# A change to a kernel

A Trainium2 kernel in raw Bass. Each change is traced through the code before it is run; then its result is given, and at the end why.

## The inputs

From the reference program:

~~~python
kernel_name = 'mk_xattn_seq_d4_seqx_r4_3a11d9'
~~~

The reference program's inputs, by name, type and shape:

~~~text
x: float32 [8, 112, 512]
ctx_1024: float32 [8, 375, 256]
pos_1xS: int32 [1, 112]
mask_BxS_ik0: int32 [8, 112]
mask_BxS2_bk0: bool [8, 375]
L0_xattn_ln_in_w: float32 [512]
L0_xattn_ln_post_attn_w: float32 [512]
L0_xattn_ln_post_cross_w: float32 [512]
L0_xattn_v_qkv: float32 [512, 1536]
L0_xattn_l_qkv: float32 [512, 1536]
L0_xattn_v_dense: float32 [512, 512]
L0_xattn_l_dense: float32 [512, 512]
L0_xattn_cq_w: float32 [512, 256]
L0_xattn_ckv_w: float32 [256, 512]
L0_xattn_cdense_w: float32 [256, 512]
L0_xattn_v_gate: float32 [512, 1376]
L0_xattn_v_up: float32 [512, 1376]
L0_xattn_v_down: float32 [1376, 512]
L0_xattn_l_gate: float32 [512, 1376]
L0_xattn_l_up: float32 [512, 1376]
L0_xattn_l_down: float32 [1376, 512]
L1_xattn_ln_q_g: float32 [512]
L1_xattn_ln_q_b: float32 [512]
L1_xattn_Wq: float32 [512, 1024]
L1_xattn_Wkv: float32 [256, 2048]
L1_xattn_Wo: float32 [1024, 512]
L1_xattn_attn_gate: float32 [1]
L1_xattn_ln_ff_g: float32 [512]
L1_xattn_ln_ff_b: float32 [512]
L1_xattn_W1: float32 [512, 2048]
L1_xattn_W2: float32 [2048, 512]
L1_xattn_ff_gate: float32 [1]
L2_xattn_W_mem: float32 [512, 256]
L2_xattn_W_gate: float32 [512, 1024]
L2_xattn_b_gate: float32 [512]
L2_xattn_norm_w: float32 [512]
L3_xattn_ln_q_g: float32 [512]
L3_xattn_ln_q_b: float32 [512]
L3_xattn_Wq: float32 [512, 1024]
L3_xattn_Wkv: float32 [256, 2048]
L3_xattn_Wo: float32 [1024, 512]
L3_xattn_attn_gate: float32 [1]
L3_xattn_ln_ff_g: float32 [512]
L3_xattn_ln_ff_b: float32 [512]
L3_xattn_W1: float32 [512, 2048]
L3_xattn_W2: float32 [2048, 512]
L3_xattn_ff_gate: float32 [1]
~~~

## The kernel

This version passes the check below. Parts that the changes do not touch are left out, as marked.

~~~python
from contextlib import ExitStack
import concourse.bass as bass
from concourse import mybir
F32 = mybir.dt.float32
F32R = mybir.dt.float32r
U8 = mybir.dt.uint8
I32 = mybir.dt.int32
ALU = mybir.AluOpType
ACT = mybir.ActivationFunctionType
AX_X = mybir.AxisListType.X
P = 128
SCRATCH = 1024
B, S, D = 8, 112, 512
T = B * S
HALF = T // 2
BPH = B // 2
KD = D // P
S2, CC, KEYS = 375, 256, 125
KC = CC // P
CH = S2 // KEYS
NH = 16
ITILES = 11
INNER = 1024
FF = 2048
BLOCKS = 8
SLOT = BLOCKS * P
RAW_RING = 3
RING = 4
BIG = 3.4028234663852886e38
LAG = 2
NPROB = 4
POOL = 3
STORED = [("qk", 8), ("v", 4), ("dense", 4), ("kv0", 1), ("cq", 1), ("cdense", 1), ("gu", 22), ("down", 11),
          ("kv1", 4), ("Wq1", 4), ("Wo1", 4), ("kv3", 4), ("ff1", 16), ("mem", 1), ("memT", 1), ("gate", 4),
          ("Wq3", 4), ("Wo3", 4), ("ff3", 16)]
STORED0 = {}
N_STORED = 0
for _name, _n in STORED:
    STORED0[_name] = N_STORED
    N_STORED += _n
PLAIN = {"mem", "memT", "gate"}
ETILES = 2 * ITILES
def mlp_chunks():
    out = []
    for i in range(ETILES):
        out.append(("gu", i))
        if i % 2:
            out.append(("down", i // 2))
    return out
def uses(name):
    n = dict(STORED)[name]
    if name == "gu":
        return [(half, m, c) for half in range(2) for m, c in mlp_chunks()]
    if name in ("ff1", "ff3", "gate"):
        return [(half, name, c) for half in range(2) for c in range(n)]
    return [(0, name, c) for c in range(n)]
def batches(kind, *bs):
    return [(0, kind, b) for b in bs]
def per_batch(L):
    return [u for b in range(2, B) for u in ((0, f"ctx{L}", b), (0, f"q{L}", b))]
def with_kv1(chunks):
    out = list(chunks)
    for c, u in enumerate(uses("kv1")):
        out.insert(out.index((1, "gu", 4 + 4 * c)), u)
    return out
WORK = (uses("qk") + batches("mself", 0, 1) + uses("v") + uses("dense") + batches("ctx0", 0, 1) +
        batches("mself", *range(2, B)) + uses("kv0") + uses("cq") + batches("mcross", 0, 1) +
        [u for b in range(2, B) for u in ((0, "ctx0", b), (0, "mcross", b))] + uses("cdense") + with_kv1(uses("gu")) +
        batches("ctx1", 0, 1) + uses("Wq1") + batches("q1", 0, 1) + uses("Wo1") + per_batch(1) + uses("kv3") +
        uses("ff1") + uses("mem") + uses("memT") + uses("gate") +
        batches("ctx3", 0, 1) + uses("Wq3") + batches("q3", 0, 1) + uses("Wo3") + per_batch(3) + uses("ff3"))
MASKINGS = ("mself", "mcross")
USES = [u for u in WORK if u[1] not in ("q1", "q3") + MASKINGS]
USES_OF = {name: uses(name) for name in ("kv0", "kv1", "kv3")}
USE_NO = {u: n for n, u in enumerate(USES)}
SPLITS = [u for u in WORK if u[1] not in PLAIN and u[1] not in MASKINGS]
SPLIT_NO = {u: n for n, u in enumerate(SPLITS)}
RING_USES = [u for u in SPLITS if u[1][:2] not in ("kv", "ct", "q1", "q3")]
RING_NO = {u: n for n, u in enumerate(RING_USES)}
VECS = ["L0_xattn_ln_in_w", "L0_xattn_ln_post_cross_w", "L0_xattn_ln_post_attn_w",
        "L1_xattn_ln_q_g", "L1_xattn_ln_q_b", "L1_xattn_ln_ff_g", "L1_xattn_ln_ff_b",
        "L2_xattn_norm_w", "L2_xattn_b_gate",
        "L3_xattn_ln_q_g", "L3_xattn_ln_q_b", "L3_xattn_ln_ff_g", "L3_xattn_ln_ff_b"]
C_ID, C_MEAN, C_ROT, C_COS, C_SIN, C_CAUSAL, C_POS, C_EVEN, C_ODD, C_H4, C_H8, C_END = (
    0, 128, 256, 384, 512, 640, 752, 753, 754, 755, 759, 767)
NORMS = [("rms", "L0_xattn_ln_in_w", None, 1e-6), ("rms", "L0_xattn_ln_post_cross_w", None, 1e-6),
         ("rms", "L0_xattn_ln_post_attn_w", None, 1e-6),
         ("ln", "L1_xattn_ln_q_g", "L1_xattn_ln_q_b", 1e-5), ("ln", "L1_xattn_ln_ff_g", "L1_xattn_ln_ff_b", 1e-5),
         ("rms", "L2_xattn_norm_w", None, 1e-6),
         ("ln", "L3_xattn_ln_q_g", "L3_xattn_ln_q_b", 1e-5), ("ln", "L3_xattn_ln_ff_g", "L3_xattn_ln_ff_b", 1e-5)]
class PoolPlan:
    def __init__(self):
        self.n = 0
        self.count = {"act": 0, "dve": 0}
        self.tiles = {}
        self.order = []
    def add(self, key, who):
        self.count[who] += 1
        self.tiles[key] = (self.n, who, self.count[who])
        self.order.append((who, self.count[who]))
        self.n += 1
        return self.n - 1
class Attention:
    def __init__(self, name, nh, nk, group, pvgroup, mask, k_heads, v_heads, sem):
        self.name, self.nh, self.nk, self.group, self.pvgroup, self.mask = name, nh, nk, group, pvgroup, mask
        self.chunks = 1 if nk <= P else CH
        self.kw = nk // self.chunks
        self.steps = B * nh
        self.k_heads, self.v_heads = k_heads, v_heads
        self.pvlag = LAG + group + 1
        self.scored = sem(name + "_scored")
        self.maxed = sem(name + "_maxed")
# ... lines 113 to 115 left out
        self.turned = sem(name + "_turned")
        self.probs_out = sem(name + "_probs_out")
        self.summed = sem(name + "_summed")
        self.out = sem(name + "_out")
        self.k_high = sem(name + "_k_high")
        self.mask_in = [sem(f"{name}_mask_in{i}") for i in range(2)]
        self.masked = sem(name + "_masked")
def build(nc, xT, ctxF, ctxK, kmask, tt, ttT, pos, walls, vecs, gates, consts, outT):
    ctx = ExitStack()
    with ctx:
        place = [SCRATCH + 128]
        def at(name, shape, dt, offset):
            return nc.alloc_sbuf_tensor_at(name, shape, dt, offset=offset)
        def sb(name, shape, dt=F32):
            size = 1 if dt == U8 else 4
            for d in shape[1:]:
                size *= d
            offset = place[0]
            place[0] += -(-size // 32) * 32
            return at(name, shape, dt, offset)
        def sem(name):
            return ctx.enter_context(nc.semaphore(name))
        raw = sb("raw", [P, RAW_RING, SLOT])
        wh = sb("wh", [P, RING, SLOT], F32R)
        wl = sb("wl", [P, RING, SLOT], F32R)
        o_h = place[0]
        kvwh = sb("kvwh", [P, 2 * FF], F32R)
        o_v = place[0]
        kvwl = sb("kvwl", [P, 2 * FF], F32R)
        qm = at("qm", [P, 2, KD, 4, S], F32, o_h)
        qmx = at("qmx", [P, 2, 2, KC, 8, S], F32R, o_h)
        vself = at("vself", [P, 2 * FF], F32, o_v)
        x = sb("x", [P, KD, T])
        o_f = place[0]
        nh_ = sb("nh", [P, KD, T], F32R)
        nl_ = sb("nl", [P, KD, T], F32R)
        ol8 = at("ol8", [P, INNER // P, T], F32R, o_f)
        fused = at("fused", [P, KD, T], F32, o_f)
        o_q = place[0]
        q1 = sb("q1", [P, INNER // P, T])
        qT = at("qT", [P, KD, T], F32, o_q)
        kT = at("kT", [P, KD, T], F32, o_q + 4 * KD * T)
        qch = at("qch", [P, KC, T], F32R, o_q)
        qcl = at("qcl", [P, KC, T], F32R, o_q + 4 * KC * T)
        kv0h = at("kv0h", [P, KC * 2 * CC], F32R, o_q + 8 * KC * T)
        kv0l = at("kv0l", [P, KC * 2 * CC], F32R, o_q + 8 * KC * T + 8 * KC * CC)
        oh8 = at("oh8", [P, INNER // P, T], F32R, o_q)
        hw = at("hw", [P, KC, T], F32, o_q)
        pc = at("pc", [P, KC, T], F32, o_q + 4 * KC * T)
        mc = at("mc", [P, KD, T], F32, o_q + 8 * KC * T)
        o_k = place[0]
        kh = sb("kh", [P, 2, 376], F32R)
        kl = sb("kl", [P, 2, 376], F32R)
        v1 = sb("v1", [P, 2, CH, 2 * P])
        ctxt = at("ctxt", [P, 4, CH * CC], F32, o_k)
        place[0] = max(place[0], o_k + 4 * 4 * CH * CC)
        o_c = place[0]
        ctxh = sb("ctxh", [P, 2, KC, 376], F32R)
        ctxl = sb("ctxl", [P, 2, KC, 376], F32R)
        ctxb = at("ctxb", [P, 2, KC, 376], F32, o_c)
        mask8 = sb("mask8", [S, 2, S2], U8)
        maskf = sb("maskf", [S, 2, S2])
        vm = sb("vm", [P, B, S])
        vml = sb("vml", [P, B, S])
        vmT = sb("vmT", [S, 2, B])
        o_s = place[0]
        scr = sb("scr", [P, 4, HALF])
        xc = sb("xc", [P, KD, HALF])
        qs = at("qs", [P, 2, 2, INNER // P, S], F32R, o_s)
        sq = sb("sq", [P, 2, HALF])
        total = sb("total", [P, HALF])
        std = sb("std", [P, HALF])
        rstd = sb("rstd", [P, HALF])
        cst = sb("cst", [P, C_END])
        vec = sb("vec", [P, len(VECS), KD])
        cosT = sb("cosT", [P, S])
        sinT = sb("sinT", [P, S])
        gate_in = sb("gate_in", [P, 4])
        gate_t = sb("gate_t", [P, 4])
        pick = sb("pick", [P, S])
        nmin = sb("nmin", [S, NPROB])
        rsum = sb("rsum", [S, NPROB])
        rinv = sb("rinv", [S, NPROB])
        eps = sb("eps", [P, 2])
        o_a = place[0]
        masked_t = sb("masked_t", [S, 2, S2])
        probs_t = sb("probs_t", [S, NPROB, S2])
        probsT_t = sb("probsT_t", [P, 2, 4 * S])
        hid_h = at("hid_h", [P, 2, HALF], F32R, o_a)
        hid_l = at("hid_l", [P, 2, HALF], F32R, o_a + 8 * HALF)
        vtmp = at("vtmp", [S, 2, D], F32, o_a)
        assert place[0] <= 229344, place[0]
        vS = vself[0:S, :].rearrange("p (b d) -> p b d", b=B)
        masked_s = [masked_t[:, i, :] for i in range(2)]
        probs = [probs_t[:, i, :] for i in range(NPROB)]
        probsT = [probsT_t[:, i, :] for i in range(2)]
        psum = ctx.enter_context(nc.psum_tensor("psum", [P, 8, 512], F32))
        def pool_bank(n):
            return psum[:, n % POOL, :]
        def s_bank(s):
            return psum[0:S, 3 + s % 2, :]
        def t_bank(g):
            return psum[:, 5 + g % 2, :]
        pv_bank = psum[:, 7, :]
        ident = cst[:, C_ID:C_ID + P]
        mean_w = cst[:, C_MEAN:C_MEAN + P]
        rot_w = cst[:, C_ROT:C_ROT + P]
        causal = cst[0:S, C_CAUSAL:C_CAUSAL + S]
        raw_in = [sem(f"raw_in{i}") for i in range(RAW_RING)]
        split_h = sem("split_h")
        split_l = sem("split_l")
        acc_step = sem("acc_step")
        acc_used = sem("acc_used")
        hid_done = sem("hid_done")
        hid_high = sem("hid_high")
        hid_low = sem("hid_low")
        nraw = sem("nraw")
        nhigh = sem("nhigh")
        raw_qk = sem("raw_qk")
        tile_ready = sem("tile_ready")
        emptied = {"act": sem("emptied_act"), "dve": sem("emptied_dve")}
        x_in = sem("x_in")
        cst_in = sem("cst_in")
        vec_in = sem("vec_in")
        tt_in = sem("tt_in")
        ttT_in = sem("ttT_in")
        laid_out = sem("laid_out")
        pad_done = sem("pad_done")
        q_high = sem("q_high")
        vmT_done = sem("vmT_done")
        pos_in = sem("pos_in")
        gate_in_s = sem("gate_in_s")
        gate_done = sem("gate_done")
        eps_done = sem("eps_done")
        onehot_done = sem("onehot_done")
        rope_done = sem("rope_done")
        fused_done = sem("fused_done")
        chain = sem("chain")
        out_done = sem("out_done")
        ctx2_in = [sem(f"ctx2_in{i}") for i in range(2)]
        ctxt_in = [sem(f"ctxt_in{i}") for i in range(4)]
        sq_ready = sem("sq_ready")
        sq_used = sem("sq_used")
        summed_up = sem("summed_up")
        std_used = sem("std_used")
        normed = sem("normed")
        centred = sem("centred")
        att_self = Attention("self", NH, S, 4, 4, "causal", 0, 0, sem)
        att_c0 = Attention("cross0", NH, S2, 1, 8, None, 8, 16, sem)
        att_1 = Attention("cross1", NH, S2, 1, 2, "keys", 2, 4, sem)
        att_2 = Attention("memory", 1, S2, 1, 1, None, 0, 0, sem)
        att_3 = Attention("cross3", NH, S2, 1, 2, "keys", 2, 4, sem)
        ATT = {"0": att_c0, "1": att_1, "3": att_3}
        plan = PoolPlan()
        chunk_last = {}
        order = [(nn, half) for nn in range(5) for half in range(2)] + [
            (5, 0), (6, 0), (5, 1), (6, 1), (7, 0), (7, 1)]
        turn_of = {key: i for i, key in enumerate(order)}
        ln_turn = {key: i for i, key in enumerate([o for o in order if NORMS[o[0]][0] == "ln"])}
        split_turn = {key: i for i, key in enumerate([o for o in order if o[0] != 5])}
        def norm_done(eng, nn, half, k=KD - 1):
            eng.wait_ge(normed, turn_of[nn, half] * KD + k + 1)
        def tile_done(eng, key):
            _, who, count = plan.tiles[key]
            eng.wait_ge(emptied[who], count)
        def hcols(half):
            return slice(half * HALF, (half + 1) * HALF)
        def bcols(b):
            return slice(b * S, (b + 1) * S)
        def by_half(ms, mpc, hooks):
            seq = []
            for half in range(2):
                for m in range(ms):
                    seq.append(("tile", half, m, m // mpc))
                    seq += hooks.get((half, m), [])
            return seq
        def qk_order(hooks):
            seq = []
            for group in range(2):
                for half in range(2):
                    for m in range(4 * group, 4 * group + 4):
                        seq.append(("tile", half, m, m))
                        seq += hooks.get((group, half, m), [])
            return seq
        def parts(nn, half, **at_):
            out = {}
            for p, key in at_.items():
                out.setdefault(key, []).append(("norm", nn, half, p))
            return out
        def both(*hooks):
            out = {}
            for h in hooks:
                for key, v in h.items():
                    out[key] = out.get(key, []) + v
            return out
        SEQ = {
# ... lines 312 to 329 left out
        for name in SEQ:
            for it in SEQ[name]:
                if it[0] == "norm" and it[3] in "as":
                    what = {"a": "m", "s": "v"}[it[3]]
                    sums.append(({"m": "mean", "v": "var"}[what], it[1], it[2]))
                    sum_no[it[1], it[2], what] = len(sums)
        MLPS = ["mlp", "ff1", "ff3"]
        HIDDEN = {"mlp": ETILES, "ff1": 16, "ff3": 16}
        hid0 = {"mlp": 0, "ff1": 2 * ETILES, "ff3": 2 * ETILES + 32}
        def hid_no(name, half, m):
            return hid0[name] + half * HIDDEN[name] + m
        def mlp_out(name, half):
            return (MLPS.index(name) * 2 + half) * KD
        X_OF_NORM = {1: "dense", 2: "cdense", 3: "mlp", 4: "Wo1", 7: "Wo3"}
# ... lines 344 to 356 left out
        def norm_src(nn):
            return fused if nn == 5 else x
        RAW = [("qk",) + it[1:3] for it in SEQ["qk"] if it[0] == "tile"]
# ... lines 360 to 375 left out
        def _(pe):
            def begin_tile(key, who):
                n = plan.add(key, who)
                if n >= POOL:
                    w, count = plan.order[n - POOL]
                    pe.wait_ge(emptied[w], count)
                return n
            def product(out, pairs):
                for i, (lhsT, rhs) in enumerate(pairs):
                    last = nc.tensor.matmul(out, lhsT, rhs, start=(i == 0), stop=(i == len(pairs) - 1))
                return last
            def product3(out, quads, ready=None):
                n = len(quads)
                for i, (ah, al, bh, bl) in enumerate(quads):
                    if ready:
                        ready(i)
                    nc.tensor.matmul(out, ah, bh, start=(i == 0), stop=False)
                    nc.tensor.matmul(out, ah, bl, start=False, stop=False)
                    last = nc.tensor.matmul(out, al, bh, start=False, stop=(i == n - 1))
                return last
            def chunk(name, c, use=0):
                u = (use, name, c)
                if name in PLAIN:
                    n = USE_NO[u]
                    pe.wait_ge(raw_in[n % RAW_RING], 16 * (n // RAW_RING + 1))
                    return raw[:, n % RAW_RING, :]
                n = RING_NO[u]
                pe.wait_ge(split_l, SPLIT_NO[u] + 1)
                return wh[:, n % RING, :], wl[:, n % RING, :]
            def norm_part(nn, half, part):
                kind = NORMS[nn][0]
                if part == "m":
                    n = begin_tile(("mean", nn, half), "dve")
                    pe.wait_ge(summed_up, sum_no[nn, half, "m"])
                    nc.tensor.matmul(pool_bank(n)[:, 0:HALF], mean_w, total[:, :], start=True, stop=True)\
                        .then_inc(tile_ready, 1)
                elif part == "v":
                    n = begin_tile(("var", nn, half), "act")
                    pe.wait_ge(summed_up, sum_no[nn, half, "v"])
                    nc.tensor.matmul(pool_bank(n)[:, 0:HALF], mean_w, total[:, :], start=True, stop=True)\
                        .then_inc(tile_ready, 1)
            def stage(name, rhs_of, nblocks, who, mpc, ready=None, nn=None):
# ... lines 418 to 421 left out
                for j, it in enumerate(seq):
# ... lines 423 to 428 left out
                    first, seen = half not in seen, seen | {half}
                    if ready and (first or name in PLAIN):
                        ready(half, m)
                    for e in range(len(who)):
# ... lines 433 to 438 left out
                        else:
                            last = product3(out, [(w[0][:, blk[i]], w[1][:, blk[i]], *rhs_of(half, i))
                                                  for i in range(nblocks)],
                                            (lambda i, half=half: norm_done(pe, nn, half, i)) if nn is not None and first
                                            and e == 0 else None)
                        last.then_inc(tile_ready, 1)
                    if name == "qk" and True:
                        yield_qk(j)
                    if last_use[key(it)] == j:
                        chunk_last[(use, name, c)] = (tile_ready, plan.n)
            qk_seen = [0]
            def yield_qk(j):
                if qk_seen[0] >= 1:
                    rotate(qk_seen[0] - 1)
                qk_seen[0] += 1
            def mlp(name, nn):
                nt = HIDDEN[name]
                def down(half, i):
# ... lines 457 to 465 left out
                    w = chunk(u[1], u[2], u[0])
                    if i == 0 and mlp_out(name, half):
                        pe.wait_ge(acc_used, mlp_out(name, half))
                    pe.wait_ge(hid_low, g + 1)
# ... lines 470 to 480 left out
                for j, it in enumerate(items):
# ... lines 482 to 487 left out
                    for e in range(2 if name == "mlp" else 1):
                        n = begin_tile((name, half, m, e), ("act", "dve")[e])
                        blk = [slice((e * KD + k) * P, (e * KD + k + 1) * P) for k in range(KD)]
                        product3(pool_bank(n)[:, 0:HALF], [(w[0][:, blk[k]], w[1][:, blk[k]], *src[k])
                                                           for k in range(KD)],
                                 (lambda k, half=half: norm_done(pe, nn, half, k)) if m == 0 and e == 0 else None)\
                            .then_inc(tile_ready, 1)
                    if name == "mlp":
# ... lines 496 to 500 left out
            def project(a, kind, i, part):
                heads = a.k_heads if kind == "K" else a.v_heads
                b, g = i * heads // NH, i * heads % NH // heads
                width = CC if a is att_c0 else INNER
                L = a.name[-1]
                both_w = (kv0h, kv0l) if a is att_c0 else (kvwh, kvwl)
                w = [t[:, 0:KC * 2 * width].rearrange("p (k n) -> p k n", k=KC) for t in both_w]
                c = [ctxh[:, b % 2], ctxl[:, b % 2]]
                pe.wait_ge(split_l, SPLIT_NO[0, "ctx" + L, b] + 1)
                if i == 0:
                    pe.wait_ge(split_l, SPLIT_NO[USES_OF["kv" + L][-1]] + 1)
                n = begin_tile((a.name, kind, i, part), "dve" if kind == "K" else "act")
                if kind == "K":
                    cols = slice(g * P, (g + 1) * P)
                    last = product3(pool_bank(n)[:, 0:376], [(w[0][:, k, cols], w[1][:, k, cols], c[0][:, k, :], c[1][:, k, :])
                                                             for k in range(KC)])
                else:
                    cols = slice(width + g * 2 * P, width + (g + 1) * 2 * P)
                    for j in ((0, 1), (2,))[part]:
                        keys = slice(j * KEYS, (j + 1) * KEYS)
                        last = product3(pool_bank(n)[0:KEYS, j % 2 * 2 * P:(j % 2 + 1) * 2 * P],
                                        [(c[0][:, k, keys], c[1][:, k, keys], w[0][:, k, cols], w[1][:, k, cols])
                                         for k in range(KC)])
                last.then_inc(tile_ready, 1)
            def scores(a, s):
                b, h = s // a.nh, s % a.nh
                out = s_bank(s)[:, 0:a.nk]
                if a is att_self:
                    ops = [(qm[:, b % 2, h // 4, h % 4, :], kT[:, h // 4, bcols(b)])]
                elif a is att_c0:
                    q = [qmx[:, b % 2, i, h // 8, h % 8, :] for i in range(2)]
                    k = [t[:, s // 8 % 2, :] for t in (kh, kl)]
                    ops = [(*q, *k)]
                elif a is att_2:
                    ops = [(hw[:, k, bcols(b)], ctxb[:, b % 2, k, 0:S2]) for k in range(KC)]
                else:
                    r = slice(64 * (h % 2), 64 * (h % 2) + 64)
                    q = [qs[r, b % 2, i, h // 2, :] for i in range(2)]
                    k = [t[r, s // 2 % 2, :] for t in (kh, kl)]
                    ops = [(*q, *k)]
                if h == 0:
                    if a is att_self:
                        pe.wait_ge(rope_done, 16)
                        if b == 0:
                            tile_done(pe, ("vproj", B - 1, 1))
                        pe.wait_ge(laid_out, b + 1)
                    elif a is att_2:
                        pe.wait_ge(ctx2_in[b % 2], 16 * (b // 2 + 1))
                        tile_done(pe, ("mem", 1, 1))
                    elif a is att_c0:
                        pe.wait_ge(laid_out, B + b + 1)
                    else:
                        pe.wait_ge(split_l, SPLIT_NO[0, "q" + a.name[-1], b] + 1)
                if a.k_heads and s % a.k_heads == 0:
                    tile_done(pe, (a.name, "K", s // a.k_heads, 0))
                if s >= 2:
                    pe.wait_ge(a.maxed if a.mask else a.exped, s - 1)
                if a.k_heads:
                    product3(s_bank(s)[:, 0:376], ops).then_inc(a.scored, 1)
                else:
                    product(out, ops).then_inc(a.scored, 1)
            def turn(a, s):
                g = s // a.group
                pe.wait_ge(a.scaled, s + 1)
                if g >= 2 and s % a.group == 0:
                    pe.wait_ge(a.probs_out, g - 1)
                for c in range(a.chunks):
                    o = (s % a.group + c) * S
                    last = nc.tensor.transpose(t_bank(g)[0:a.kw, o:o + S],
                                               probs[s % NPROB][:, c * a.kw:(c + 1) * a.kw], ident[0:S, 0:S])
                last.then_inc(a.turned, 1)
            def weigh(a, s):
                b, h = s // a.nh, s % a.nh
                g = s // a.group
                pe.wait_ge(a.probs_out, g + 1)
                if a.v_heads and s % a.v_heads == 0:
                    tile_done(pe, (a.name, "V", s // a.v_heads, 1))
                if s % a.pvgroup == 0 and s >= a.pvgroup:
                    pe.wait_ge(a.out, s // a.pvgroup)
                pT = probsT[g % 2]
                if a is att_self:
                    last = nc.tensor.matmul(pv_bank[32 * (h % 4):32 * (h % 4) + 32, 0:S], vS[:, b, 32 * h:32 * h + 32],
                                            pT[0:S, (h % 4) * S:(h % 4 + 1) * S], start=True, stop=True)
                elif a is att_c0:
                    j = h // 2
                    o = 32 * (j % 4)
                    for c in range(CH):
                        last = nc.tensor.matmul(pv_bank[o:o + 32, h % 2 * S:(h % 2 + 1) * S], v1[0:KEYS, b % 2, c, 32 * j:32 * j + 32],
                                                pT[0:KEYS, c * S:(c + 1) * S], start=(c == 0), stop=(c == CH - 1))
                elif a is att_2:
                    pe.wait_ge(ctxt_in[b % 4], 16 * (b // 4 + 1))
                    for e in range(KC):
                        last = product(pv_bank[:, e * S:(e + 1) * S],
                                       [(ctxt[0:KEYS, b % 4, c * CC + e * P:c * CC + (e + 1) * P], pT[0:KEYS, c * S:(c + 1) * S])
                                        for c in range(CH)])
                else:
                    o, ov = 64 * (h % 2), 64 * (h % 4)
                    for c in range(CH):
                        last = nc.tensor.matmul(pv_bank[o:o + 64, 0:S], v1[0:KEYS, s // 4 % 2, c, ov:ov + 64],
                                                pT[0:KEYS, c * S:(c + 1) * S], start=(c == 0), stop=(c == CH - 1))
                last.then_inc(a.summed, 1)
            def attention(a):
                for s in range(a.steps + a.pvlag):
                    if s < a.steps:
                        scores(a, s)
                        for unit in projected(a, s):
                            project(a, *unit)
                    if 0 <= s - LAG < a.steps:
                        turn(a, s - LAG)
                    if s >= a.pvlag:
                        weigh(a, s - a.pvlag)
            pe.wait_ge(cst_in, 16)
            pe.wait_ge(onehot_done, 1)
            for i, c in enumerate((C_COS, C_SIN)):
                n = begin_tile(("table", i), "act")
                nc.tensor.matmul(pool_bank(n)[:, 0:S], cst[0:S, c:c + P], scr[0:S, 0, 0:S],
                                 start=True, stop=True).then_inc(tile_ready, 1)
            def nhl(half, i):
                return nh_[:, i, hcols(half)], nl_[:, i, hcols(half)]
            def rotate(i):
                pe.wait_ge(raw_qk, i + 1)
                n = begin_tile(("rot", i), "dve")
                nc.tensor.matmul(pool_bank(n)[:, 0:HALF], rot_w, scr[:, i % 2, :],
                                 start=True, stop=True).then_inc(tile_ready, 1)
            stage("qk", nhl, KD, ("dve", "dve"), 1, nn=0)
            rotate(len(RAW) - 1)
            wv = [chunk("v", c) for c in range(4)]
            for b in range(B):
                for e in range(2):
                    n = begin_tile(("vproj", b, e), ("act", "dve")[e])
                    quads = []
                    for k in range(KD):
                        h_, l_ = wv[2 * e + k // 2]
                        cols = slice((k % 2) * D, (k % 2) * D + D)
                        quads.append((nh_[:, k, bcols(b)], nl_[:, k, bcols(b)], h_[:, cols], l_[:, cols]))
                    product3(pool_bank(n)[0:S, :], quads).then_inc(tile_ready, 1)
            for c in range(4):
                chunk_last[(0, "v", c)] = (tile_ready, plan.n)
            attention(att_self)
            stage("dense", nhl, KD, ("dve", "dve"), 1,
                  ready=lambda half, m: pe.wait_ge(att_self.out, att_self.steps // 4))
            for unit in projected(att_c0, -1):
                project(att_c0, *unit)
            stage("cq", nhl, KD, ("dve",), 2, nn=1)
            attention(att_c0)
            stage("cdense", nhl, KC, ("dve",), 4, ready=lambda half, m: pe.wait_ge(att_c0.out, att_c0.steps // 8))
            mlp("mlp", 2)
            for L, a, nq, nf in ((1, att_1, 3, 4), (3, att_3, 6, 7)):
                for unit in projected(a, -1):
                    project(a, *unit)
                stage(f"Wq{L}", nhl, KD, ("act",), 2, nn=nq)
                attention(a)
                stage(f"Wo{L}", lambda half, i: (oh8[:, i, hcols(half)], ol8[:, i, hcols(half)]), 8, ("dve",), 1,
                      ready=lambda half, m, a=a: pe.wait_ge(a.out, a.steps // 2))
                mlp(f"ff{L}", nf)
                if L == 1:
                    stage("mem", lambda half, i: x[:, i, hcols(half)], KD, ("act",), 2,
                          ready=lambda half, m: pe.wait_ge(acc_used, mlp_out("ff1", half) + KD))
                    attention(att_2)
                    stage("memT", lambda half, i: pc[:, i, hcols(half)], KC, ("act",), 4,
                          ready=lambda half, m: pe.wait_ge(att_2.out, B))
                    stage("gate", lambda half, i: (x if i < KD else mc)[:, i % KD, hcols(half)], 8, ("act",), 1,
                          ready=lambda half, m: tile_done(pe, ("memT", 1, KD - 1)))
        @block.scalar
        def _(act):
            given = [0]
            def empty(key):
                n, who, count = plan.tiles[key]
                given[0] += 1
                assert who == "act" and count == given[0]
                act.wait_ge(tile_ready, n + 1)
                return pool_bank(n)
            def norm_part(nn, half, part):
                kind, wname, bname, e = NORMS[nn]
                if part == "s":
                    for k in range(KD):
                        i = turn_of[nn, half] * KD + k
                        if kind == "rms":
                            x_ready(act, nn, half, k)
                        elif k < KD - 1:
                            act.wait_ge(centred, ln_turn[nn, half] * (KD - 1) + k + 1)
                        else:
                            tile_done(act, ("mean", nn, half))
                        if i >= 2:
                            act.wait_ge(sq_used, i - 1)
                        src = norm_src(nn)[:, k, hcols(half)] if kind == "rms" else xc[:, k, :]
                        nc.scalar.activation(sq[:, i % 2, :], src, ACT.Square).then_inc(sq_ready, 1)
                elif part == "v":
                    bank = empty(("var", nn, half))
                    if turn_of[nn, half] >= 1:
                        act.wait_ge(std_used, turn_of[nn, half])
                    nc.scalar.activation(std[:, :], bank[:, 0:HALF], ACT.Sqrt,
                                         bias=eps[:, 0:1] if e == 1e-6 else eps[:, 1:2]).then_inc(emptied["act"], 1)
                elif part == "f" and nn != 5:
                    for k in range(KD):
                        act.wait_ge(nraw, split_turn[nn, half] * KD + k + 1)
                        if kind == "ln":
                            ins = nc.scalar.activation(nh_[:, k, hcols(half)], xc[:, k, :], ACT.Identity,
                                                       bias=vec[:, VECS.index(bname), k:k + 1])
                        else:
                            ins = nc.scalar.copy(nh_[:, k, hcols(half)], xc[:, k, :])
                        ins.then_inc(nhigh, 1)
            def stage(name, each):
                for it in SEQ[name]:
                    if it[0] == "norm":
                        norm_part(*it[1:])
                    elif each:
                        each(it[1], it[2])
            def context(a, b):
                if a is att_2:
                    act.dma_start(ctxb[:, b % 2, :, 0:S2], ctxF[b]).then_inc(ctx2_in[b % 2], 16)
                elif a.mask == "keys":
                    if b >= 2:
                        act.wait_ge(a.masked, b - 1)
                    act.dma_start(mask8[:, b % 2, :], kmask[b].partition_broadcast(S)).then_inc(a.mask_in[b % 2], 16)
            def project(a, kind, i, part):
                if kind == "K":
                    n = plan.tiles[a.name, kind, i, part][0]
                    act.wait_ge(tile_ready, n + 1)
                    bank = pool_bank(n)
                    if i >= 2:
                        act.wait_ge(a.scored, a.k_heads * (i - 1))
                    nc.scalar.copy(kh[:, i % 2, :], bank[:, 0:376]).then_inc(a.k_high, 1)
                    return
                bank = empty((a.name, kind, i, part))
                if i >= 2:
                    act.wait_ge(a.summed, a.v_heads * (i - 1))
                w = (2, 1)[part] * 2 * P
                dst = v1[0:KEYS, i % 2, 2 * part:2 * part + (2, 1)[part], :]
                nc.scalar.copy(dst.rearrange("p c n -> p (c n)"), bank[0:KEYS, 0:w]).then_inc(emptied["act"], 1)
            def attention(a):
                for s in range(a.steps + LAG):
                    if s < a.steps:
                        act.wait_ge(a.maxed, s + 1)
                        if s >= NPROB:
                            act.wait_ge(a.turned, s - NPROB + 1)
                        src = masked_s[s % 2][:, 0:a.nk] if a.mask else s_bank(s)[:, 0:a.nk]
                        nc.scalar.activation(probs[s % NPROB][:, 0:a.nk], src, ACT.Exp, scale=-1.0,
                                             bias=nmin[:, s % NPROB:s % NPROB + 1],
                                             accum_out=rsum[:, s % NPROB:s % NPROB + 1]).then_inc(a.exped, 1)
                        for unit in projected(a, s):
                            project(a, *unit)
                        if a.mask == "keys" and s % NH == NH - 1 and s // NH + 2 < B:
                            context(a, s // NH + 2)
                        if a is att_2 and s + 2 < B:
                            context(a, s + 2)
                    t = s - LAG
                    if t >= 0 and t % a.group == a.group - 1:
                        g = t // a.group
                        act.wait_ge(a.turned, t + 1)
                        if g >= 2:
                            act.wait_ge(a.summed, (g - 1) * a.group)
                        w = max(a.group, a.chunks) * S
                        nc.scalar.copy(probsT[g % 2][0:a.kw, 0:w], t_bank(g)[0:a.kw, 0:w]).then_inc(a.probs_out, 1)
                        if a is att_2 and 2 <= g and g + 2 < B:
                            key_major(g + 2)
            def key_major(b):
                act.dma_start(ctxt[0:KEYS, b % 4, :], ctxK[b]).then_inc(ctxt_in[b % 4], 16)
            act.dma_start(x[:, :, :], xT).then_inc(x_in, 16)
            act.dma_start(vec[:, :, :], vecs).then_inc(vec_in, 16)
            act.dma_start(gate_in[:, :], gates.partition_broadcast(P)).then_inc(gate_in_s, 16)
            act.wait_ge(eps_done, 2)
            act.wait_ge(gate_in_s, 16)
            nc.scalar.activation(gate_t[:, :], gate_in[:, :], ACT.Tanh).then_inc(gate_done, 1)
            for i, dst in enumerate((cosT, sinT)):
                bank = empty(("table", i))
                nc.scalar.copy(dst[:, :], bank[:, 0:S]).then_inc(emptied["act"], 1)
            stage("qk", None)
            act.wait_ge(vmT_done, 2)
            for b in range(B):
                bank = empty(("vproj", b, 0))
                if b >= 2:
                    tile_done(act, ("vproj", b - 2, 1))
                nc.scalar.activation(vtmp[:, b % 2, :], bank[0:S, :], ACT.Copy,
                                     scale=vmT[:, 0, b:b + 1]).then_inc(emptied["act"], 1)
            attention(att_self)
            stage("dense", None)
            for unit in projected(att_c0, -1):
                project(att_c0, *unit)
            def cq(half, m):
                n = plan.tiles["cq", half, m][0]
                act.wait_ge(tile_ready, n + 1)
                nc.scalar.mul(qch[:, m, hcols(half)], pool_bank(n)[:, 0:HALF], -0.25).then_inc(q_high, 1)
            stage("cq", cq)
            attention(att_c0)
            for b in range(2):
                context(att_1, b)
            stage("cdense", None)
            def hidden(name):
                nt = HIDDEN[name]
                def high(g, src):
                    if name == "mlp":
                        act.wait_ge(hid_done, g + 1)
                    if g >= 2:
                        act.wait_ge(acc_step, g - 1)
                    nc.scalar.copy(hid_h[:, g % 2, :], src).then_inc(hid_high, 1)
                def each(half, m):
                    g = hid_no(name, half, m)
                    if name == "mlp" and m >= 1:
                        high(g - 1, scr[:, 2 + (g - 1) % 2, :])
                    bank = empty((name, half, m, 0))
                    if name == "mlp":
                        if g >= 2:
                            act.wait_ge(hid_done, g - 1)
                        nc.scalar.activation(scr[:, g % 2, :], bank[:, 0:HALF], ACT.Silu).then_inc(emptied["act"], 1)
                        if m == nt - 1:
                            high(g, scr[:, 2 + g % 2, :])
                    else:
                        if g >= 2:
                            act.wait_ge(hid_low, g - 1)
                        nc.scalar.activation(scr[:, g % 2, :], bank[:, 0:HALF], ACT.Gelu).then_inc(emptied["act"], 1)
                        tile_done(act, (name, half, m, 0))
                        high(g, scr[:, g % 2, :])
                return each
            stage("mlp", hidden("mlp"))
            for L, a in ((1, att_1), (3, att_3)):
                for unit in projected(a, -1):
                    project(a, *unit)
                def wq(half, m, L=L):
                    bank = empty((f"Wq{L}", half, m))
                    nc.scalar.mul(q1[:, m, hcols(half)], bank[:, 0:HALF], -0.125).then_inc(emptied["act"], 1)
                stage(f"Wq{L}", wq)
                attention(a)
                if L == 1:
                    for b in range(2):
                        context(att_2, b)
                    act.wait_ge(att_1.summed, att_1.steps)
                    for b in range(4):
                        key_major(b)
                stage(f"Wo{L}", None)
                stage(f"ff{L}", hidden(f"ff{L}"))
                if L == 1:
                    def memp(half, m):
                        bank = empty(("mem", half, m))
                        nc.scalar.mul(hw[:, m, hcols(half)], bank[:, 0:HALF], -float(D) ** -0.5).then_inc(emptied["act"], 1)
                    stage("mem", memp)
                    attention(att_2)
                    act.wait_ge(att_1.masked, B)
                    for b in range(2):
                        context(att_3, b)
                    def memt(half, m):
                        bank = empty(("memT", half, m))
                        nc.scalar.copy(mc[:, m, hcols(half)], bank[:, 0:HALF]).then_inc(emptied["act"], 1)
                    stage("memT", memt)
                    def fgate(half, m):
                        i = half * KD + m
                        bank = empty(("gate", half, m))
                        if i >= 2:
                            act.wait_ge(fused_done, i - 1)
                        nc.scalar.activation(scr[:, i % 2, :], bank[:, 0:HALF], ACT.Sigmoid,
                                             bias=vec[:, VECS.index("L2_xattn_b_gate"), m:m + 1])\
                            .then_inc(emptied["act"], 1)
                    stage("gate", fgate)
        @block.vector
        def _(dve):
            given = [0]
            links = [0]
            def link(ins):
                links[0] += 1
                ins.then_inc(chain, 1)
                return links[0]
            def empty(key):
                n, who, count = plan.tiles[key]
                given[0] += 1
                assert who == "dve" and count == given[0]
                dve.wait_ge(tile_ready, n + 1)
                return pool_bank(n)
            def sum_free(nn, half, what):
                j = sum_no[nn, half, what] - 2
                if j >= 0:
                    dve.wait_ge(tile_ready, plan.tiles[sums[j]][0] + 1)
# ... lines 872 to 930 left out
            def stage(name, each):
                for it in SEQ[name]:
                    if it[0] == "norm":
                        norm_part(*it[1:])
                    elif each:
                        each(it[1], it[2])
            def residual(name, gate=None):
                def each(half, m):
                    bank = empty((name, half, m))
                    xs = x[:, m, hcols(half)]
                    if gate is None:
                        ins = nc.vector.tensor_add(xs, bank[:, 0:HALF], xs)
                    else:
                        ins = nc.vector.scalar_tensor_tensor(xs, bank[:, 0:HALF], gate_t[:, gate:gate + 1], xs,
                                                             ALU.mult, ALU.add)
                    ins.then_inc(emptied["dve"], 1)
                return each
            def out_group(a, p):
                dve.wait_ge(a.summed, (p + 1) * a.pvgroup)
                s = p * a.pvgroup
                b, h = s // a.nh, s % a.nh
                if a is att_2:
                    nc.vector.tensor_copy(pc[:, :, bcols(b)], pv_bank[:, 0:KC * S].rearrange("p (e s) -> p e s", e=KC))\
                        .then_inc(a.out, 1)
                    return
                t = h // a.pvgroup
                src = pv_bank[:, 0:S]
                if a is att_c0:
                    src = pick[:, :]
                    dve.wait_ge(chain, link(nc.vector.tensor_scalar(src, pv_bank[:, 0:S], cst[:, C_EVEN:C_EVEN + 1], None,
# ... lines 961 to 968 left out
            def project(a, kind, i, part):
                if kind == "V":
                    return
                bank = empty((a.name, kind, i, part))
                dve.wait_ge(a.k_high, i + 1)
                nc.vector.tensor_sub(kl[:, i % 2, :], bank[:, 0:376], kh[:, i % 2, :].bitcast(F32))\
                    .then_inc(emptied["dve"], 1)
            def attention(a):
                for s in range(a.steps + a.pvlag):
# ... lines 978 to 982 left out
                    if s < a.steps:
# ... lines 984 to 986 left out
                        if a.mask:
                            if a.mask == "keys" and h == 0:
                                dve.wait_ge(a.mask_in[b % 2], 16 * (b // 2 + 1))
                                nc.vector.tensor_scalar(maskf[:, b % 2, :], mask8[:, b % 2, :], -BIG, BIG,
# ... lines 991 to 1008 left out
                    w = s - a.pvlag
                    if w >= 0 and w % a.pvgroup == a.pvgroup - 1:
                        out_group(a, w // a.pvgroup)
            for t in (ctxh, ctxl):
# ... lines 1013 to 1075 left out
            def qk(half, m):
                i = done[0]
                done[0] += 1
                out = scr[:, i % 2, :]
                t = experts("qk", half, m, -float(32) ** -0.5 if m < KD else 1.0, out)
                dve.sem_inc(emptied["dve"], 1)
                nc.vector.tensor_add(out, out, t).then_inc(raw_qk, 1)
                dve.wait_ge(raw_qk, i + 1)
                if i >= 1:
                    rope(i - 1)
# ... lines 1086 to 1093 left out
            def dense(half, m):
                xs = x[:, m, hcols(half)]
                out = scr[:, m % 2, :]
                t = experts("dense", half, m, 1.0, out)
                dve.wait_ge(chain, link(nc.vector.tensor_add(xs, xs, out)))
                nc.vector.tensor_add(xs, xs, t).then_inc(emptied["dve"], 1)
# ... lines 1100 to 1102 left out
            def cq(half, m):
                i = half * KC + m
                bank = empty(("cq", half, m))
                dve.wait_ge(q_high, i + 1)
                nc.vector.scalar_tensor_tensor(qcl[:, m, hcols(half)], bank[:, 0:HALF], -0.25,
                                               qch[:, m, hcols(half)].bitcast(F32), ALU.mult, ALU.subtract)\
                    .then_inc(emptied["dve"], 1)
# ... lines 1110 to 1112 left out
            def hidden(name, gate=None):
                nt = HIDDEN[name]
                def low(g, src):
                    dve.wait_ge(hid_high, g + 1)
                    nc.vector.tensor_sub(hid_l[:, g % 2, :], src, hid_h[:, g % 2, :].bitcast(F32)).then_inc(hid_low, 1)
                def each(half, m):
# ... lines 1119 to 1137 left out
                    if m == nt - 1:
                        dve.wait_ge(acc_step, g + 1)
                        for k in range(KD):
                            xs, acc = x[:, k, hcols(half)], psum[:, 4 + k, 0:HALF]
                            if gate is None:
                                ins = nc.vector.tensor_add(xs, acc, xs)
                            else:
# ... lines 1145 to 1150 left out
            for L, a in ((1, att_1), (3, att_3)):
# ... lines 1152 to 1157 left out
                if L == 1:
                    stage("mem", None)
                    attention(att_2)
                    stage("memT", None)
                    def fuse(half, m):
                        i = half * KD + m
                        cols = hcols(half)
                        tile_done(dve, ("gate", half, m))
                        t = scr[:, 2 + i % 2, :]
                        dve.wait_ge(chain, link(nc.vector.tensor_mul(t, scr[:, i % 2, :], mc[:, m, cols])))
                        nc.vector.tensor_add(fused[:, m, cols], t, x[:, m, cols]).then_inc(fused_done, 1)
                    stage("gate", fuse)
        @block.gpsimd
        def _(pool):
            def projected_all(a, b):
                return 1 + max(plan.tiles[a.name, "K", (b + 1) * NH // a.k_heads - 1, 0][0],
                               plan.tiles[a.name, "V", (b + 1) * NH // a.v_heads - 1, 1][0])
            def slot(u):
# ... lines 1176 to 1187 left out
                if name[:3] == "ctx":
                    a = ATT[name[-1]]
                    if c < 2 and a is att_c0:
                        pool.wait_ge(pad_done, 4)
                    if c < 2 and a is att_3:
                        pool.wait_ge(att_2.scored, B)
                    if c >= 2:
                        pool.wait_ge(tile_ready, projected_all(a, c - 2))
# ... lines 1196 to 1212 left out
            def lay_out(u):
# ... lines 1214 to 1219 left out
                else:
                    if b == 0:
                        pool.wait_ge(att_self.summed, att_self.steps)
                    tile_done(pool, ("cq", b // BPH, 1))
                    if b >= 2:
# ... lines 1225 to 1264 left out
def kernel(**inputs):
# ... lines 1266 to 1268 left out
    def get(name):
        return np.asarray(inputs[name])
    def blocks(w, m):
        k_tiles = -(-w.shape[0] // P)
        out = np.zeros((k_tiles, P, P), w.dtype)
        part = w[:, m * P:(m + 1) * P]
        for k in range(k_tiles):
            rows = part[k * P:(k + 1) * P]
            out[k, :rows.shape[0], :rows.shape[1]] = rows
        return list(out)
    def v(name):
        return get(name)
    walls = np.zeros((N_STORED, P, SLOT), np.float32)
    def put(name, c, blist):
        for i, blk in enumerate(blist):
            walls[STORED0[name] + c][:, i * P:(i + 1) * P] = blk
    def put_tiles(name, ms, mpc, weights):
        for m in range(ms):
            if m % mpc == 0:
                acc = []
            for w in weights:
                acc += blocks(w, m)
            if m % mpc == mpc - 1 or m == ms - 1:
                put(name, m // mpc, acc)
    def out_blocks(w, k):
        out = np.zeros((P, D), w.dtype)
        rows = w[k * P:(k + 1) * P]
        out[:rows.shape[0]] = rows
        return [out[:, m * P:(m + 1) * P] for m in range(KD)]
# ... lines 1298 to 1322 left out
    def rows_first(w):
        k = w.shape[0] // P
        return np.ascontiguousarray(w.reshape(k, P, w.shape[1]).transpose(1, 0, 2).reshape(P, -1))
# ... lines 1326 to 1339 left out
    emb = np.tile(freqs, (1, P // 16))
# ... lines 1341 to 1353 left out
    after = np.concatenate([types[1:], np.zeros_like(types[:1])])
# ... lines 1355 to 1369 left out
    args = [nc.dram_tensor(f"in_{n}", a.shape, mybir.dt.from_np(a.dtype), kind="ExternalInput").ap()
            for n, a in arrays.items()]
    out = nc.dram_tensor("outT", [P, KD, T], F32, kind="ExternalOutput").ap()
# ... lines 1373 to 1377 left out
~~~

## The check

Each version is built for the chip and then run in the instruction-level simulator with its race detector on. The run must end, and the outputs must be finite and agree with the reference within bounds. A version can fail by a data race, a semaphore race, a deadlock, NaN or inf, wrong values, a read of memory that it has not written, or a refusal by the build. The simulator fills memory that was never written with NaN and refuses most reads of bytes that still belong to an earlier tile.

## Change 1, to the kernel above

~~~diff
--- before.py
+++ after.py
@@ -29,6 +29,7 @@
 BIG = 3.4028234663852886e38
 LAG = 2
 NPROB = 4
+NTURN = 3
 POOL = 3
 STORED = [("qk", 8), ("v", 4), ("dense", 4), ("kv0", 1), ("cq", 1), ("cdense", 1), ("gu", 22), ("down", 11),
           ("kv1", 4), ("Wq1", 4), ("Wo1", 4), ("kv3", 4), ("ff1", 16), ("mem", 1), ("memT", 1), ("gate", 4),
@@ -200,7 +201,7 @@
         o_a = place[0]
         masked_t = sb("masked_t", [S, 2, S2])
         probs_t = sb("probs_t", [S, NPROB, S2])
-        probsT_t = sb("probsT_t", [P, 2, 4 * S])
+        probsT_t = sb("probsT_t", [P, NTURN, 4 * S])
         hid_h = at("hid_h", [P, 2, HALF], F32R, o_a)
         hid_l = at("hid_l", [P, 2, HALF], F32R, o_a + 8 * HALF)
         vtmp = at("vtmp", [S, 2, D], F32, o_a)
@@ -208,7 +209,7 @@
         vS = vself[0:S, :].rearrange("p (b d) -> p b d", b=B)
         masked_s = [masked_t[:, i, :] for i in range(2)]
         probs = [probs_t[:, i, :] for i in range(NPROB)]
-        probsT = [probsT_t[:, i, :] for i in range(2)]
+        probsT = [probsT_t[:, i, :] for i in range(NTURN)]
         psum = ctx.enter_context(nc.psum_tensor("psum", [P, 8, 512], F32))
         def pool_bank(n):
             return psum[:, n % POOL, :]
@@ -577,7 +578,7 @@
                     tile_done(pe, (a.name, "V", s // a.v_heads, 1))
                 if s % a.pvgroup == 0 and s >= a.pvgroup:
                     pe.wait_ge(a.out, s // a.pvgroup)
-                pT = probsT[g % 2]
+                pT = probsT[g % NTURN]
                 if a is att_self:
                     last = nc.tensor.matmul(pv_bank[32 * (h % 4):32 * (h % 4) + 32, 0:S], vS[:, b, 32 * h:32 * h + 32],
                                             pT[0:S, (h % 4) * S:(h % 4 + 1) * S], start=True, stop=True)
@@ -748,12 +749,12 @@
                     if t >= 0 and t % a.group == a.group - 1:
                         g = t // a.group
                         act.wait_ge(a.turned, t + 1)
-                        if g >= 2:
-                            act.wait_ge(a.summed, (g - 1) * a.group)
+                        if g >= NTURN:
+                            act.wait_ge(a.summed, (g - NTURN + 1) * a.group)
                         w = max(a.group, a.chunks) * S
-                        nc.scalar.copy(probsT[g % 2][0:a.kw, 0:w], t_bank(g)[0:a.kw, 0:w]).then_inc(a.probs_out, 1)
-                        if a is att_2 and 2 <= g and g + 2 < B:
-                            key_major(g + 2)
+                        nc.scalar.copy(probsT[g % NTURN][0:a.kw, 0:w], t_bank(g)[0:a.kw, 0:w]).then_inc(a.probs_out, 1)
+                        if a is att_2 and NTURN <= g and g - NTURN + 4 < B:
+                            key_major(g - NTURN + 4)
             def key_major(b):
                 act.dma_start(ctxt[0:KEYS, b % 4, :], ctxK[b]).then_inc(ctxt_in[b % 4], 16)
             act.dma_start(x[:, :, :], xT).then_inc(x_in, 16)
~~~

### Trace

1. The diff, hunk by hunk.
   - `NTURN = 3` is a new module constant.
   - `probsT_t` goes from `[P, 2, 4 * S]` to `[P, NTURN, 4 * S]`. It is the last `sb` in the list, so no offset behind it moves.
   - `probsT` becomes a list of three views.
   - In `weigh`, the PE reads `probsT[g % NTURN]`.
   - In the scalar `attention`, the slot becomes `g % NTURN`. The wait on `a.summed` becomes `(g - NTURN + 1) * a.group` for `g >= NTURN`. The call `key_major(g + 2)` becomes `key_major(g - NTURN + 4)` under a new guard; it touches `ctxt` and `ctxt_in`.

2. Space, since the old layout may be close to `assert place[0] <= 229344`. In bytes per partition:
   - The start is 1152. `raw` 12288 gives 13440; `wh` and `wl` 16384 each give 46208; `kvwh` and `kvwl` 16384 each give 78976.
   - `x`, `nh`, `nl` at 14336 each give 121984. `q1` 28672 gives 150656, which is `o_k`.
   - `kh` and `kl` 3008 each, then `v1` 6144, give 162816. The max with `o_k + 12288` gives 162944.
   - `ctxh` and `ctxl` 6016 each give 174976; `mask8` 768 gives 175744; `maskf` 3008 gives 178752; `vm` and `vml` 3584 each give 185920; `vmT` 64 gives 185984.
   - `scr` and `xc` 7168 each give 200320; `sq` 3584 gives 203904; `total`, `std`, `rstd` 1792 each give 209280.
   - `cst` 3072, `vec` 224, `cosT` and `sinT` 448 each, `gate_in` and `gate_t` 32 each, `pick` 448, and four of 32 give 214112, which is `o_a`.
   - `masked_t` 3008 gives 217120; `probs_t` 6016 gives 223136. `probsT_t` is now 3 * 448 * 4 = 5376, giving 228512.

   The assert holds with 832 bytes left, and 228512 is inside the 224 KiB (229376) that the Trainium skill's SBUF page gives as active per partition on trn2.

3. Aliases at `o_a`: `hid_h` and `hid_l` cover `o_a` to `o_a + 7168`, and `vtmp` covers 4096 bytes. `probsT_t` starts at `o_a + 9024`. The third slot therefore overlaps no printed alias.

4. Is the slot reused before its reader has finished? The Activation copy of group g writes slot g % 3, last read by `weigh` for group g - 3. Each `weigh` step ends in `last.then_inc(a.summed, 1)`, so groups 0 to g - 3 are done at `(g - 2) * a.group`.
   - `att_self`, group 4: g = 3 writes slot 0 and waits for 4, which is steps 0 to 3, all of group 0. g = 16 writes slot 1 and waits for 56; group 13 ends at step 55. The last, g = 31, writes slot 1 and waits for 116; group 28 ends at step 115.
   - Group 1: g = 3 waits for 1, g = 127 for 125, and the old reader is step 124.

   The increment is on the final matmul of a step, and the Trainium skill's TensorE page states that MATMULs complete in program order. The count is exact.

5. Does the reader see the right bytes? `weigh` waits `a.probs_out >= g + 1` and takes `g % NTURN`; the copy wrote the same index. Widths: `w = max(a.group, a.chunks) * S` is 448 for `att_self` and 336 otherwise, within 448. Rows are `0:a.kw`, 112 or 125, and the PE reads `0:S` or `0:KEYS`. The third slot's first write, at g = 2, precedes its first read through that same wait.

6. The turned PSUM banks stay at two: `t_bank(g)` is 5 + g % 2. Did the earlier copy timing matter to them? The PE's `turn` waits `a.probs_out >= g - 1` for g >= 2, so the copy of group g - 2 has finished before its bank is rewritten. The copy waits `a.turned >= t + 1`. Neither line depended on the relaxed `summed` wait.

7. The first groups of the next attention have no `summed` wait, now for g = 0, 1, 2. Slot 2 may still hold the previous attention's last groups (for example, `att_self` g = 29 in slot 2). The copy at g = 2 waits for the new attention's `turned`, incremented by a transpose that the PE issues after every `weigh` of the previous `attention(a)`. In-order completion on the PE covers those reads, so this closes.

8. `key_major` in `att_2` (group 1, eight steps). Guard: `NTURN <= g` and g + 1 < 8, so g = 3, 4, 5, 6 load batches 4, 5, 6, 7. With the four loaded up front, every batch is loaded exactly once. At g = 3 the load goes into slot 0, last read by `weigh(0)`; the wait just passed is `summed >= 1`. At g = 6 batch 7 goes into slot 3, read by `weigh(3)`, and the wait is `summed >= 4`. Had `key_major(g + 2)` been kept with the looser wait, slot 1 would have been overwritten at g = 3 before `weigh(1)` was ordered; the new argument avoids that. Semaphore `ctxt_in[0]` goes 16, then 32; the second increment comes after `weigh(0)`, which itself waited for 16, so the wait cannot be met by the wrong DMA.

9. Can the later load stall the PE in a circle? `pvlag` is 2 + 1 + 1 = 4. `weigh(4)` runs in PE trip 8 and needs batch 4, issued in Activation trip 5 after `turned >= 4` (PE trip 5) and `summed >= 1` (PE trip 4). `weigh(7)` runs in PE trip 11 and needs batch 7 from Activation trip 8, which wants `turned >= 7` (PE trip 8) and `summed >= 4` (PE trip 7). All needs point backwards. The copy wait is only weaker than before, so it adds no cycle.

10. Did anything else on the Activation queue lean on the older, stronger wait? The exp into `probs` has `a.turned >= s - NPROB + 1`. V copies into `v1` wait `a.summed >= a.v_heads * (i - 1)` themselves. `kh` copies wait `a.scored`. `context(att_2, s + 2)` follows `a.maxed >= s + 1`, after the scores that read `ctxb`. The initial `key_major` calls stand behind `act.wait_ge(att_1.summed, att_1.steps)`. DVE's `out_group` waits `a.summed` itself. Parts of the DVE and Pool bodies are left out, so their own waits cannot be checked; the printed ones do not use `probs_out`.

11. Weighing: no fault appears in the printed lines. The riskiest new access is the DMA into `ctxt` slot (g + 1) % 4, closed by `act.wait_ge(a.summed, (g - NTURN + 1) * a.group)` together with the shifted `key_major(g - NTURN + 4)`. Space closes with 832 bytes to spare. The remaining risk lies in unseen DVE or Pool lines that might have relied on the tighter coupling. The forecast is a pass.

Verdict before the run: it passes the check (chance of passing: 94 in 100).

### Result

The version passed the check.

## Why change 1 passed

A near version failed with a data race:

~~~text
RaceCondition: Single-core race (core 0)
WRITE(ctxt_76) without proper synchronization with prior op READ(ctxt_76) which is PE instruction #7556, but this WRITE is only synchronized with PE instructions through #7555. The current op is SDMA packets on HWDGE queue of Activation (qActDynamicHW) engines 0,1,2,3,4 (#22 on engine 0).
Prior Instruction I-10336 :  PE Matmult wait:S[ctxt_in0]>=16 out=[dt.float32@psum_set+3584:[[4096, 128], [1, 112]]] in=[dt.float32@probsT_t_105_set:[[1344, 125], [1, 112]], dt.float32@ctxt_76_set:[[3072, 125], [1, 128]]] start_tensor_calc=True stop_tensor_calc=False tile_size=(128, 128) tile_position=(0, 0) 
[cut]
~~~

From that version to this one:

~~~diff
--- before.py
+++ after.py
@@ -754,6 +754,6 @@
                         w = max(a.group, a.chunks) * S
                         nc.scalar.copy(probsT[g % NTURN][0:a.kw, 0:w], t_bank(g)[0:a.kw, 0:w]).then_inc(a.probs_out, 1)
-                        if a is att_2 and 2 <= g and g + 2 < B:
-                            key_major(g + 2)
+                        if a is att_2 and NTURN <= g and g - NTURN + 4 < B:
+                            key_major(g - NTURN + 4)
             def key_major(b):
                 act.dma_start(ctxt[0:KEYS, b % 4, :], ctxK[b]).then_inc(ctxt_in[b % 4], 16)
~~~

The place most likely to break is the reload of `ctxt`, which has four slots and no reader wait of its own. `key_major` borrows the wait that Activation passes for `probsT`: `act.wait_ge(a.summed, (g - NTURN + 1) * a.group)`, under `if g >= NTURN:`. In `att_2`, group g then proves `weigh(g - 3)` done, so the slot that may be reloaded is that of batch g - 3, now for batch `g - NTURN + 4`. At g = 3 batch 4 enters slot 0 after `summed >= 1`; at g = 6 batch 7 enters slot 3 after `summed >= 4`.

The near version kept `2 <= g` and `key_major(g + 2)`. At g = 2 it has no `summed` wait, only `turned >= 3`, yet it loads batch 4 into slot 0. The message fits: the prior read is a PE Matmult of `ctxt_76` waiting `S[ctxt_in0]>=16`, which is batch 0's value, hence the first matmul of `weigh(0)`. PE issues `turn(2)` just before `weigh(0)`, so #7555 is likely its last transpose and #7556 lies one past what the DMA is ordered after.

The rule comes from the code's counts and the message; the Trainium skill adds that any semaphore wait for a DMA happens on the issuing sequencer.

On a chip. No chip run of this version is shown, and a pass in the simulator leaves that open.

The trace in hindsight. The forecast was right. Step 8 decided it: it tied each reload to the slot that the relaxed `summed` wait releases, and saw that keeping `key_major(g + 2)` would race. It placed that race at g = 3 in slot 1; the near version already races at g = 2 in slot 0, where no `summed` wait exists, and the message shows that pair. Its statement about g = 3 still follows from the counts (not run). Recounted, the 228512 bytes, the waits 4, 56, 116 and 125, the `att_2` trips and the `ctxt_in` values hold. Step 10 left the unseen DVE and Pool lines open; the pass settles that doubt for the checker only.

To carry over. When a ring is deepened and its reuse wait loosened, find every other write that borrows that wait, as the `ctxt` reload does here, and shift its trip and index by the same amount, checking the first trip where the wait is skipped.
